# A change to a kernel

A Trainium2 kernel in raw Bass. Each change is traced through the code before it is run; then its result is given, and at the end why.

## The inputs

From the reference program:

~~~python
kernel_name = 'mk_xattn_ffn_d1_seqx_r2_c2380f'
_drawn_inputs = setup_inputs
def setup_inputs(seed: int=0):
    np.random.seed(seed)
    _w = jnp.asarray
    def _rec_inputs():
        import jax
        import jax.numpy as jnp
        _rk = jax.random.key(seed)
        x = -0.0003929 + 0.9999 * jax.random.normal(jax.random.fold_in(_rk, 1), (8, 512, 2048), jnp.float32)
        _lenS = 512 - jax.random.randint(jax.random.fold_in(_rk, 7), (8,), 0, max(1, 512 // 4) + 1, jnp.int32)
        _lenS2 = 512 - jax.random.randint(jax.random.fold_in(_rk, 8), (8,), 0, max(1, 512 // 4) + 1, jnp.int32)
        _ctx_4096P = jax.random.normal(jax.random.fold_in(_rk, 11), (8, 16, 2048), jnp.float32)
        _ctx_4096c = jax.random.dirichlet(jax.random.fold_in(_rk, 511), 0.3 * jnp.ones((16,), jnp.float32), (8, 512))
        _ctx_4096t = jnp.einsum('bsk,bkd->bsd', _ctx_4096c, _ctx_4096P)
        _ctx_4096t = _ctx_4096t * jax.lax.rsqrt(jnp.mean(jnp.square(_ctx_4096t)) + 1e-12) * 0.953939
        ctx_4096 = 2.81802e-05 + 1.00001 * (_ctx_4096t + 0.3 * jax.random.normal(jax.random.fold_in(_rk, 611), (8, 512, 2048), jnp.float32))
        return (x, ctx_4096)
    x, ctx_4096 = _rec_inputs()
    def _L0_xattn_setup():
        import jax, jax.numpy as jnp
        import numpy as np
        EMB_DIM = 256
        HEADS = 8
        key = jax.random.key(seed)
        kq, kk, kv = jax.random.split(key, 3)
        B, C, N = (8, EMB_DIM, 2048)
        q = jax.random.normal(kq, (B, C, N), dtype=jnp.float32)
        k = jax.random.normal(kk, (B, C, N), dtype=jnp.float32)
        v = jax.random.normal(kv, (B, C, N), dtype=jnp.float32)
        return {'q': q, 'k': k, 'v': v}
    _L0_xattn_all = _L0_xattn_setup()
    _L0_xattn_in = {k: v for k, v in _L0_xattn_all.items() if k in ()}
    del _L0_xattn_all
    def _L0_ffn_setup():
        import jax, jax.numpy as jnp
        import numpy as np
        LORA_SCALE = 16.0 / jnp.sqrt(16.0)
        TOP_K = 2
        key = jax.random.key(seed)
        k1, k2, k3, k4 = jax.random.split(key, 4)
        B_, S, D, O, E, R = (4, 1024, 2048, 2048, 4, 16)
        x = jax.random.normal(k1, (B_, S, D), dtype=jnp.float32)
        router_w = jax.random.normal(k2, (E, D), dtype=jnp.float32) * 0.02
        A = jax.random.normal(k3, (E, R, D), dtype=jnp.float32) * 0.02
        B = jax.random.normal(k4, (O,), dtype=jnp.float32)
        B = jax.random.normal(k4, (E, O, R), dtype=jnp.float32) * 0.02
        return {'x': x, 'router_w': router_w, 'A': A, 'B': B}
    _L0_ffn_all = _L0_ffn_setup()
    _L0_ffn_in = {k: v for k, v in _L0_ffn_all.items() if k in ('router_w', 'A', 'B')}
    del _L0_ffn_all
    return {'x': x, 'ctx_4096': ctx_4096, 'L0_ffn_router_w': _L0_ffn_in['router_w'], 'L0_ffn_A': _L0_ffn_in['A'], 'L0_ffn_B': _L0_ffn_in['B']}
def setup_inputs(seed=0):
    import zlib
    import numpy as np
    out = dict(_drawn_inputs(seed))
    spreads = {}
    factors = {}
    for name, (base, spread) in spreads.items():
        noise = np.random.default_rng([zlib.crc32(name.encode()), seed]).standard_normal(out[name].shape)
        drawn = base * np.exp(spread * noise) if base else spread * noise
        out[name] = jnp.asarray(drawn.astype(out[name].dtype))
    for name, factor in factors.items():
        out[name] = (out[name] * factor).astype(out[name].dtype)
    return out
~~~

## The kernel

This version passes the check below. Parts that the changes do not touch are left out, as marked.

~~~python
from contextlib import ExitStack
import concourse.bass as bass
from concourse import mybir
P = 128
ALU = mybir.AluOpType
ACT = mybir.ActivationFunctionType
AX = mybir.AxisListType
F32 = mybir.dt.float32
F32R = mybir.dt.float32r
BF16 = mybir.dt.bfloat16
EPS = 1e-5
LORA_SCALE = 4.0
RING = 4
G = 4
CH = 4
DH = 64
class Tile:
# ... lines 18 to 22 left out
        return Tile(self.turn, self.c - n)
    def count(self, per_tile, more=0):
        return self.turn * (4 * per_tile) + (self.c * per_tile + more)
    def uses(self, by=1):
        return self.turn * by + (self.c // RING) * by
    @property
    def slot(self):
        return self.c % RING
    @property
    def par(self):
        return self.c % 2
    def live(self, tiles):
        return not isinstance(self.turn, int) or 0 <= 4 * self.turn + self.c < tiles
def after(eng, sem, value):
    if not isinstance(value, int) or value > 0:
        eng.wait_ge(sem, value)
def run_slots(nc, eng, first, last, loop_first, loop_last, body):
    turns = (loop_last - loop_first + 1) // 4
    for s in range(first, loop_first):
        body(Tile(0, s))
    with eng.Fori(0, turns) as turn:
        for j in range(4):
            body(Tile(turn, loop_first + j))
    for s in range(loop_first + 4 * turns, last + 1):
        body(Tile(0, s))
def xattn_lora_moe_kernel(nc, x, ctx_in, router_w, A, B, out):
    NB, C, N = x.shape
    E, R, _ = A.shape
    ER = E * R
    NT = NB * C // P
    NCH = N // P
    W = N // G
    NQ = 96
    assert NCH == G * CH and ER == 64 and ER + E <= NQ and W == 512 and P == 2 * DH
    x_rows = x.rearrange("b c n -> (b c) n")
    ctx_rows = ctx_in.rearrange("b c n -> (b c) n")
    out_rows = out.rearrange("b c n -> (b c) n")
    with ExitStack() as stack:
        def sb(name, shape, dt=F32):
            return stack.enter_context(nc.sbuf_tensor(name, shape, dt))
        def bank(name, shape=(P, 512)):
            return stack.enter_context(nc.psum_tensor(name, list(shape), F32))
        def sem(name):
            return stack.enter_context(nc.semaphore(name))
        ctx_sb = sb("ctx_sb", [P, RING, N])
        x_sb = sb("x_sb", [P, RING, N])
        x1_sb = sb("x1_sb", [P, RING, N])
        q_sb = sb("q_sb", [P, 2, N])
        vT = sb("vT", [P, 2, CH, P + 2])
        ekT = sb("ekT", [P, 2, CH, P])
# ... lines 73 to 79 stand in the diff
        bn_parts = sb("bn_parts", [P, RING, G, 6])
        bn_out = sb("bn_out", [P, RING, 2])
        var1e = sb("var1e", [P, RING])
        rstd1 = sb("rstd1", [P, RING])
        nbias1 = sb("nbias1", [P, RING])
        rz = sb("rz", [P, RING])
        x1_sums = sb("x1_sums", [P, RING, G])
        x1_sum = sb("x1_sum", [P, RING])
        negmean2 = sb("negmean2", [P, RING])
        x1_sq = sb("x1_sq", [P, RING, G])
        var2 = sb("var2", [P, RING])
        var2e = sb("var2e", [P, RING])
        rstd2 = sb("rstd2", [P, RING])
        cen = sb("cen", [P, NQ])
        lmax = sb("lmax", [P, 1])
        lbias = sb("lbias", [P, 1])
        beats = sb("beats", [P, E, 2 * E])
        beats_m = sb("beats_m", [P, E, 2 * E])
        rank = sb("rank", [P, E])
        gexp = sb("gexp", [P, E])
        gsel = sb("gsel", [P, E])
        gsum = sb("gsum", [P, 1])
        grec = sb("grec", [P, 1])
        gscale = sb("gscale", [P, 1])
        mid = sb("mid", [P, ER])
        mid_hl = sb("mid_hl", [P, 2, ER], F32R)
        midT = sb("midT", [P, P], F32R)
        ident = sb("ident", [P, P])
        minus_half = sb("minus_half", [P, 1])
        ones = sb("ones", [P, P])
        order_mask = sb("order_mask", [P, E, 2 * E])
        w_rows = sb("w_rows", [NQ, N])
        wT = sb("wT", [P, NCH, NQ])
        w_sums = sb("w_sums", [P, NQ])
        b_rows = sb("b_rows", [P, E, NCH, R])
        b_twice = sb("b_twice", [P, NCH, 2, E, R])
        b_hi = sb("b_hi", [P, N], F32R)
        b_lo = sb("b_lo", [P, N], F32R)
        ctxT_ps = bank("ctxT_ps")
        attn_ps = bank("attn_ps")
        x1T_ps = bank("x1T_ps")
        delta_ps = bank("delta_ps")
        kv_ps = bank("kv_ps")
        raw_ps = bank("raw_ps")
        num_ps = bank("num_ps", (P, 2, 512))
        ctx_landed = [sem(f"ctx_landed{i}") for i in range(RING)]
        x_landed = [sem(f"x_landed{i}") for i in range(RING)]
        out_stored = [sem(f"out_stored{i}") for i in range(RING)]
        w_landed = sem("w_landed")
        r_landed = sem("r_landed")
        b_landed = [sem(f"b_landed{e}") for e in range(E)]
# ... lines 131 to 144 left out
        num_done = sem("num_done")
        attn_done = sem("attn_done")
        x1T_done = sem("x1T_done")
        raw_done = sem("raw_done")
        midT_done = sem("midT_done")
# ... lines 150 to 153 left out
        squares_made = sem("squares_made")
        gexp_made = sem("gexp_made")
# ... lines 156 to 158 left out
        bn_parts_made = sem("bn_parts_made")
# ... lines 160 to 163 left out
        rz_made = sem("rz_made")
        kv_copied = sem("kv_copied")
        rden_made = sem("rden_made")
        attnT_made = sem("attnT_made")
        x1_made = sem("x1_made")
        x1_sum_made = sem("x1_sum_made")
        negmean2_made = sem("negmean2_made")
        var2_made = sem("var2_made")
        var2e_made = sem("var2e_made")
        rstd2_made = sem("rstd2_made")
        cen_made = sem("cen_made")
        lmax_made = sem("lmax_made")
        lbias_made = sem("lbias_made")
        beats_made = sem("beats_made")
        beats_masked = sem("beats_masked")
        rank_made = sem("rank_made")
        gsel_made = sem("gsel_made")
        grec_made = sem("grec_made")
        gscale_made = sem("gscale_made")
        mid_made = sem("mid_made")
        mid_hi_made = sem("mid_hi_made")
        mid_lo_made = sem("mid_lo_made")
        out_made = sem("out_made")
        ctx_shifted = sem("ctx_shifted")
        def cols(g):
            return slice(g * W, (g + 1) * W)
        POOL_CONSTS = 8 + 2 * (E - 1)
        block = stack.enter_context(nc.Block())
        @block.sync
        def _(sp):
            def load_ctx(t):
                sp.dma_start(ctx_sb[:, t.slot, :], ctx_rows[bass.ts(t.count(1), P), :]).then_inc(ctx_landed[t.slot], 16)
            def load_x(t):
                sp.dma_start(x_sb[:, t.slot, :], x_rows[bass.ts(t.count(1), P), :]).then_inc(x_landed[t.slot], 16)
            load_ctx(Tile(0, 0))
            load_x(Tile(0, 0))
            sp.dma_start(w_rows[0:ER, :], A.rearrange("e r n -> (e r) n")).then_inc(w_landed, 16)
            sp.wait_ge(w_pad, 1)
            sp.dma_start(w_rows[ER:ER + E, :], router_w).then_inc(r_landed, 16)
            load_ctx(Tile(0, 1))
            load_x(Tile(0, 1))
            for e in range(E):
                sp.dma_start(b_rows[:, e, :, :], B[e].rearrange("(p j) r -> p j r", j=NCH)).then_inc(b_landed[e], 16)
            for t in (2, 3):
                load_ctx(Tile(0, t))
                load_x(Tile(0, t))
            def slot(s):
                if (s + 4).live(NT):
                    if s.live(NT):
                        after(sp, ctxT_done, s.count(G, G))
                    load_ctx(s + 4)
# ... lines 215 to 225 stand in the diff
        def _(pool):
            pool.memset(ident[:], 0.0).then_inc(ident_zeroed, 1)
            pool.wait_ge(ident_zeroed, 1)
            pool.affine_select(out=ident[:], in_=ident[:], compare_op=ALU.not_equal, fill=1.0, base=0,
                               pattern=[[-1, P]], channel_multiplier=1).then_inc(ident_made, 1)
            pool.wait_ge(ident_made, 1)
            order = order_mask
            fills = [(ones[:], 1.0), (vT[:, 0, :, P:P + 2], 1.0), (vT[:, 1, :, P:P + 2], 1.0), (kv_bd[:], 0.0),
                     (minus_half[:], -0.5), (order[:], 0.0)]
            fills += [(kv_bd[h * DH:(h + 1) * DH, :, h * (DH + 1) + DH:h * (DH + 1) + DH + 1], 1.0) for h in range(2)]
            fills += [(order[:, e, e + 1:E], 1.0) for e in range(E - 1)]
            fills += [(order[:, e, E:E + e], 1.0) for e in range(1, E)]
            assert len(fills) == POOL_CONSTS
            for n, (what, value) in enumerate(fills):
                if n >= 1:
                    pool.wait_ge(pool_consts, n)
                pool.memset(what, value).then_inc(pool_consts, 1)
            def root(t, var, rstd, ready, made):
                if t.live(NT):
                    after(pool, ready, t.count(1, 1))
                    pool.tensor_tensor(rstd[:, t.slot:t.slot + 1], var[:, t.slot:t.slot + 1], minus_half[:],
                                       ALU.pow).then_inc(made, 1)
            def slot(s):
                root(s - 3, var2e, rstd2, var2e_made, rstd2_made)
                t = s + 1
                if t.live(NT):
                    after(pool, kmax_made, t.count(1, 1))
                    pool.tensor_tensor(ctx_sb[:, t.slot, :], ctx_sb[:, t.slot, :],
                                       kmax[:, t.slot:t.slot + 1].to_broadcast([P, N]),
                                       ALU.subtract).then_inc(ctx_shifted, 1)
                root(s + 1, var1e, rstd1, var1e_made, rstd1_made)
            run_slots(nc, pool, -1, NT + 2, 4, NT - 2, slot)
        @block.tensor
        def _(pe):
            pe.wait_ge(ident_made, 1)
            pe.wait_ge(w_landed, 16)
            pe.wait_ge(r_landed, 16)
            for g in range(G):
                if g >= 1:
                    pe.wait_ge(wT_copied, g)
                for j in range(CH):
                    c = g * CH + j
                    mm = pe.transpose(x1T_ps[:, j * NQ:(j + 1) * NQ], w_rows[:, c * P:(c + 1) * P], ident[0:NQ, 0:NQ])
                mm.then_inc(wT_turned, 1)
            pe.wait_ge(pool_consts, POOL_CONSTS)
            pe.wait_ge(wT_copied, G)
            for c in range(NCH):
                mm = pe.matmul(raw_ps[:, 0:NQ], ones[:], wT[:, c, :], start=(c == 0), stop=(c == NCH - 1))
            mm.then_inc(w_summed, 1)
            def turn_b():
                pe.wait_ge(b_twice_made, 2)
                for g in range(G):
                    if g >= 1:
                        pe.wait_ge(b_lo_made, g)
                    for j in range(CH):
                        mm = pe.transpose(delta_ps[:, j * P:(j + 1) * P],
                                          b_twice[:, g * CH + j, :, :, :].rearrange("p d e r -> p (d e r)"), ident[:])
                    mm.then_inc(b_turned, 1)
            def turn_ctx(t, g):
                if not t.live(NT):
# ... lines 286 to 289 left out
                for j in range(CH):
                    c = g * CH + j
                    mm = pe.transpose(ctxT_ps[:, j * P:(j + 1) * P], ctx_sb[:, t.slot, c * P:(c + 1) * P], ident[:])
                mm.then_inc(ctxT_done, 1)
            def kv(t, g):
                if not t.live(NT):
                    return
                if g == 0:
                    after(pe, kv_copied, t.count(2))
                after(pe, kvT_made, t.count(2 * G, 2 * g + 2))
                for j in range(CH):
                    mm = pe.matmul(kv_ps[:, 0:P + 2], ekT[:, g % 2, j, :], vT[:, g % 2, j, :],
                                   start=(g == 0 and j == 0), stop=(g == G - 1 and j == CH - 1))
                mm.then_inc(kv_done, 1)
            def numerator(t, g):
                if not t.live(NT):
                    return
                if g == 0:
                    after(pe, kv_copied, t.count(2, 2))
                after(pe, q_made, t.count(G, g + 1))
                after(pe, attnT_made, t.count(G, g))
                for j in range(CH):
                    c = g * CH + j
                    at = (j % 2) * 2 * (DH + 1)
                    mm = pe.matmul(num_ps[:, j // 2, at:at + 2 * (DH + 1)], q_sb[:, t.par, c * P:(c + 1) * P],
                                   kv_bd[:, t.par, :], start=True, stop=True)
                mm.then_inc(num_done, 1)
            def turn_attn(t, g):
                if not t.live(NT):
                    return
                after(pe, attnT_made, t.count(G, g + 1))
                after(pe, x1_made, t.count(G, g))
                for j in range(CH):
                    mm = pe.transpose(attn_ps[:, j * P:(j + 1) * P], attnT[:, g % 2, j, :], ident[:])
                mm.then_inc(attn_done, 1)
            def turn_x1(t, g):
                if not t.live(NT):
                    return
                after(pe, x1_made, t.count(G, g + 1))
                after(pe, x1T_copied, t.count(G, g))
                for j in range(CH):
                    c = g * CH + j
                    mm = pe.transpose(x1T_ps[:, j * P:(j + 1) * P], x1_sb[:, t.slot, c * P:(c + 1) * P], ident[:])
                mm.then_inc(x1T_done, 1)
            def project(t, g):
                if not t.live(NT):
                    return
                if g == 0:
                    after(pe, cen_made, t.count(1))
                after(pe, x1T_copied, t.count(G, g + 1))
                for j in range(CH):
                    mm = pe.matmul(raw_ps[:, 0:NQ], x1T[:, g % 2, j, :], wT[:, g * CH + j, :],
                                   start=(g == 0 and j == 0), stop=(g == G - 1 and j == CH - 1))
                mm.then_inc(raw_done, 1)
            def turn_mid(t):
                if not t.live(NT):
                    return
                after(pe, mid_lo_made, t.count(1, 1))
                after(pe, out_made, t.count(G))
                pe.transpose(delta_ps[:, 0:P], mid_hl[:].rearrange("p d m -> p (d m)").bitcast(F32),
                             ident[:]).then_inc(midT_done, 1)
            def delta(t, g):
                if not t.live(NT):
                    return
                after(pe, midT_copied, t.count(1, 1))
                after(pe, out_made, t.count(G, g))
                pe.matmul(delta_ps[:], midT[:], b_hi[:, cols(g)], start=True, stop=False)
                pe.matmul(delta_ps[:], midT[:], b_lo[:, cols(g)], start=False, stop=True).then_inc(delta_done, 1)
            def slot(s):
                if isinstance(s.turn, int) and s.c == 1:
                    turn_b()
                if isinstance(s.turn, int) and s.c == 3:
                    pe.wait_ge(b_lo_made, G)
                for g in range(G):
                    turn_ctx(s, g)
                    if g >= 1:
                        kv(s, g - 1)
                    turn_x1(s - 2, g)
# ... lines 368 to 384 stand in the diff
                act.wait_ge(wT_turned, g + 1)
                act.activation(wT[:, g * CH:(g + 1) * CH, :],
                               x1T_ps[:, 0:CH * NQ].rearrange("p (j w) -> p j w", j=CH), ACT.Copy).then_inc(wT_copied, 1)
            act.wait_ge(w_summed, 1)
            act.activation(w_sums[:], raw_ps[:, 0:NQ], ACT.Copy).then_inc(w_sums_copied, 1)
            def b_parts():
                for g in range(G):
                    act.wait_ge(b_turned, g + 1)
                    act.activation(b_hi[:].rearrange("k (p j) -> k j p", j=NCH)[:, g * CH:(g + 1) * CH, :],
                                   delta_ps[:].rearrange("k (j p) -> k j p", j=CH), ACT.Copy).then_inc(b_hi_made, 1)
            def transposed_ctx(t, g):
                if not t.live(NT):
                    return
                after(act, ctxT_done, t.count(G, g + 1))
                after(act, kv_done, t.count(G, g - 1))
                act.activation(vT[:, g % 2, :, 0:P], ctxT_ps[:].rearrange("p (j c) -> p j c", j=CH),
                               ACT.Copy).then_inc(kvT_made, 1)
                act.activation(ekT[:, g % 2, :, :], ctxT_ps[:].rearrange("p (j c) -> p j c", j=CH),
                               ACT.Exp).then_inc(kvT_made, 1)
            def query(t, g):
                if not t.live(NT):
                    return
                if g == 0:
                    after(act, nbias1_made, t.count(1, 1))
                after(act, num_done, (t - 2).count(G, g + 1))
                act.activation(q_sb[:, t.par, cols(g)], x_sb[:, t.slot, cols(g)], ACT.Exp,
                               bias=nbias1[:, t.slot:t.slot + 1],
                               scale=rstd1[:, t.slot:t.slot + 1]).then_inc(q_made, 1)
            def copy_x1T(t, g):
                if not t.live(NT):
                    return
                after(act, x1T_done, t.count(G, g + 1))
                after(act, raw_done, t.count(G, g - 1))
                act.activation(x1T[:, g % 2, :, :], x1T_ps[:].rearrange("p (j c) -> p j c", j=CH),
                               ACT.Copy).then_inc(x1T_copied, 1)
            def square(t, g):
                if not t.live(NT):
                    return
                if g == 0:
                    after(act, negmean2_made, t.count(1, 1))
                after(act, squares_made, t.count(G, g - 1))
# ... lines 426 to 431 stand in the diff
                after(act, lbias_made, t.count(1, 1))
                act.activation(gexp[:], cen[:, ER:ER + E], ACT.Exp, bias=lbias[:, 0:1],
                               scale=rstd2[:, t.slot:t.slot + 1]).then_inc(gexp_made, 1)
            def copy_midT(t):
                if not t.live(NT):
                    return
                after(act, midT_done, t.count(1, 1))
                after(act, delta_done, t.count(G))
                act.activation(midT[:], delta_ps[:, 0:P], ACT.Copy).then_inc(midT_copied, 1)
            def slot(s):
                if isinstance(s.turn, int) and s.c == 1:
# ... lines 443 to 455 stand in the diff
        def _(dve):
            def b_twice_parts():
                for e in range(E):
                    dve.wait_ge(b_landed[e], 16)
                for d in range(2):
                    dve.tensor_copy(b_twice[:, :, d, :, :], b_rows[:].rearrange("p e j r -> p j e r")).then_inc(b_twice_made, 1)
            def b_low():
                for g in range(G):
                    dve.wait_ge(b_hi_made, g + 1)
                    hi = b_hi[:].rearrange("k (p j) -> k j p", j=NCH)[:, g * CH:(g + 1) * CH, :]
                    lo = b_lo[:].rearrange("k (p j) -> k j p", j=NCH)[:, g * CH:(g + 1) * CH, :]
                    dve.tensor_tensor(lo, delta_ps[:].rearrange("k (j p) -> k j p", j=CH), hi,
                                      ALU.subtract).then_inc(b_lo_made, 1)
            def max_part(t, g):
                if not t.live(NT):
                    return
                if g == 0:
                    after(dve, ctx_landed[t.slot], t.uses(16) + 16)
# ... lines 474 to 479 stand in the diff
                dve.tensor_reduce(kmax[:, t.slot:t.slot + 1], kmax_parts[:, t.slot, :], AX.X,
                                  ALU.max).then_inc(kmax_made, 1)
            def bn_part(t, g):
                if not t.live(NT):
                    return
                if g == 0:
                    after(dve, x_landed[t.slot], t.uses(16) + 16)
                dve.bn_stats(bn_parts[:, t.slot, g, :], x_sb[:, t.slot, cols(g)]).then_inc(bn_parts_made, 1)
            def ln1(t, step):
                if not t.live(NT):
                    return
                i = t.slot
                if step == 0:
                    dve.bn_aggr(bn_out[:, i, :], bn_parts[:, i, :, :].rearrange("p g s -> p (g s)")).then_inc(bn_made, 1)
                if step == 1:
                    after(dve, bn_made, t.count(1, 1))
                    dve.tensor_scalar(var1e[:, i:i + 1], bn_out[:, i, 1:2], EPS, None, ALU.add).then_inc(var1e_made, 1)
                if step == 2:
                    after(dve, rstd1_made, t.count(1, 1))
                    dve.tensor_scalar(nbias1[:, i:i + 1], bn_out[:, i, 0:1], rstd1[:, i:i + 1], -1.0, ALU.mult,
                                      ALU.mult).then_inc(nbias1_made, 1)
            def kv_recip(t):
                if not t.live(NT):
# ... lines 503 to 528 stand in the diff
                    return
                if g == 0:
                    after(dve, out_stored[t.slot], t.uses(16))
                after(dve, attn_done, t.count(G, g + 1))
                dve.scalar_tensor_tensor(out=x1_sb[:, t.slot, cols(g)], in0=attn_ps[:], scalar=kmax[:, t.slot:t.slot + 1],
                                         in1=x_sb[:, t.slot, cols(g)], op0=ALU.add, op1=ALU.add,
                                         accum_out=x1_sums[:, t.slot, g:g + 1]).then_inc(x1_made, 1)
            def mean2(t, step):
                if not t.live(NT):
                    return
                i = t.slot
                if step == 0:
                    after(dve, x1_made, t.count(G, G))
                    dve.tensor_reduce(x1_sum[:, i:i + 1], x1_sums[:, i, :], AX.X, ALU.add).then_inc(x1_sum_made, 1)
                if step == 1:
# ... lines 544 to 598 stand in the diff
                after(dve, delta_done, t.count(G, g + 1))
                dve.tensor_tensor(x1_sb[:, t.slot, cols(g)], delta_ps[:], x1_sb[:, t.slot, cols(g)],
                                  ALU.add).then_inc(out_made, 1)
            def slot(s):
# ... lines 603 to 638 stand in the diff
    import numpy as _np
    import concourse.bacc as _bacc
    from concourse import mybir as _mybir
    from concourse.bass_utils import run_bass_kernel_spmd as _run
    nc = _bacc.Bacc("TRN2", target_bir_lowering=False, num_devices=1)
    arrays, args = {}, []
    for name in _INS:
        a = _np.ascontiguousarray(inputs[name])
        arrays[f"in_{name}_dram"] = a
        args.append(nc.dram_tensor(f"in_{name}_dram", a.shape, _mybir.dt.from_np(a.dtype), kind="ExternalInput").ap())
    for i, (shape, dtype) in enumerate(_OUTS):
        dt = _mybir.dt.from_np(_np.dtype(dtype))
        args.append(nc.dram_tensor(f"out_{i}_dram", shape, dt, kind="ExternalOutput").ap())
    xattn_lora_moe_kernel(nc, *args)
    r = _run(nc, [arrays], core_ids=[0])
    return r.results[0]["out_0_dram"]
~~~

## The check

Each version is built for the chip and then run in the instruction-level simulator with its race detector on. The run must end, and the outputs must be finite and agree with the reference within bounds. A version can fail by a data race, a semaphore race, a deadlock, NaN or inf, wrong values, a read of memory that it has not written, or a refusal by the build. The simulator fills memory that was never written with NaN and refuses most reads of bytes that still belong to an earlier tile.

## Change 1, to the kernel above

~~~diff
--- before.py
+++ after.py
@@ -73,7 +73,7 @@
         attnT = sb("attnT", [P, 2, CH, P])
         x1T = sb("x1T", [P, 2, CH, P])
         kv_bd = sb("kv_bd", [P, 2, 2 * (DH + 1)])
-        rden = sb("rden", [P, 2, 2 * CH])
+        rden = sb("rden", [P, 2, CH])
         junk = sb("junk", [P, 2, W], BF16)
         kmax_parts = sb("kmax_parts", [P, RING, G])
         kmax = sb("kmax", [P, RING])
@@ -215,11 +215,11 @@
                 if (s + 3).live(NT) and (s - 1).live(NT):
                     after(sp, x1_made, (s - 1).count(G, G))
                     load_x(s + 3)
-                if (s - 3).live(NT):
-                    t = s - 3
+                if (s - 4).live(NT):
+                    t = s - 4
                     after(sp, out_made, t.count(G, G))
                     sp.dma_start(out_rows[bass.ts(t.count(1), P), :], x1_sb[:, t.slot, :]).then_inc(out_stored[t.slot], 16)
-            run_slots(nc, sp, 0, NT + 2, 4, NT - 5, slot)
+            run_slots(nc, sp, 0, NT + 3, 4, NT - 5, slot)
             for i in range(RING):
                 sp.wait_ge(out_stored[i], 16 * (NT // RING))
         @block.gpsimd
@@ -368,17 +368,19 @@
                     if g >= 1:
                         project(s - 2, g - 1)
                         turn_attn(s - 1, g - 1)
-                    if g == 1:
+                    else:
+                        delta(s - 4, G - 1)
+                    if g == 2:
                         turn_mid(s - 3)
                     numerator(s - 1, g)
-                    if g >= 1:
-                        delta(s - 3, g - 1)
+                    if g >= 2:
+                        delta(s - 3, g - 2)
                 kv(s, G - 1)
                 project(s - 2, G - 1)
                 turn_attn(s - 1, G - 1)
-                delta(s - 3, G - 1)
+                delta(s - 3, G - 2)
             pe.wait_ge(w_sums_copied, 1)
-            run_slots(nc, pe, 0, NT + 2, 4, NT - 1, slot)
+            run_slots(nc, pe, 0, NT + 3, 4, NT - 1, slot)
         @block.scalar
         def _(act):
             for g in range(G):
@@ -426,6 +428,15 @@
                 act.activation(junk[:, g % 2, :], x1_sb[:, t.slot, cols(g)], ACT.Square,
                                bias=negmean2[:, t.slot:t.slot + 1],
                                accum_out=x1_sq[:, t.slot, g:g + 1]).then_inc(squares_made, 1)
+            def copy_kv(t):
+                if not t.live(NT):
+                    return
+                after(act, rz_made, t.count(1, 1))
+                after(act, num_done, (t - 1).count(G))
+                for h in range(2):
+                    rows = slice(h * DH, (h + 1) * DH)
+                    act.activation(kv_bd[rows, t.par, h * (DH + 1):h * (DH + 1) + DH], kv_ps[rows, h * DH:(h + 1) * DH],
+                                   ACT.Copy, scale=rz[rows, t.slot:t.slot + 1]).then_inc(kv_copied, 1)
             def gate_exp(t):
                 if not t.live(NT):
                     return
@@ -443,13 +454,14 @@
                     b_parts()
                 for g in range(G):
                     transposed_ctx(s, g)
+                    copy_x1T(s - 2, g)
+                    if g == 2:
+                        copy_midT(s - 3)
+                    query(s, g)
                     if g == 0:
                         gate_exp(s - 3)
-                    copy_x1T(s - 2, g)
-                    if g == 1:
-                        copy_midT(s - 3)
-                    query(s, g)
                     square(s - 2, g)
+                copy_kv(s)
             act.wait_ge(pool_consts, POOL_CONSTS)
             run_slots(nc, act, 0, NT + 2, 4, NT - 1, slot)
         @block.vector
@@ -474,6 +486,8 @@
                 dve.tensor_reduce(kmax_parts[:, t.slot, g:g + 1], ctx_sb[:, t.slot, cols(g)], AX.X,
                                   ALU.max).then_inc(kmax_parts_made, 1)
             def max_whole(t):
+                if (t - 1).live(NT):
+                    after(dve, bn_parts_made, (t - 1).count(G, G))
                 if not t.live(NT):
                     return
                 after(dve, kmax_parts_made, t.count(G, G))
@@ -503,26 +517,19 @@
                     return
                 after(dve, kv_done, t.count(G, G))
                 dve.reciprocal(rz[:, t.slot:t.slot + 1], kv_ps[:, P:P + 1]).then_inc(rz_made, 1)
-            def copy_kv(t):
-                if not t.live(NT):
-                    return
-                after(dve, rz_made, t.count(1, 1))
-                after(dve, num_done, (t - 1).count(G))
-                for h in range(2):
-                    rows = slice(h * DH, (h + 1) * DH)
-                    dve.tensor_scalar(kv_bd[rows, t.par, h * (DH + 1):h * (DH + 1) + DH], kv_ps[rows, h * DH:(h + 1) * DH],
-                                      rz[rows, t.slot:t.slot + 1], None, ALU.mult).then_inc(kv_copied, 1)
+            heads = num_ps[:, :, 0:4 * (DH + 1)].rearrange("p b (k w) -> p b k w", w=DH + 1)
+            def den_recip(t, g):
+                if not t.live(NT):
+                    return
+                after(dve, num_done, t.count(G, g + 1))
+                dve.reciprocal(rden[:], heads[:, :, :, DH]).then_inc(rden_made, 1)
             def normalise(t, g):
                 if not t.live(NT):
                     return
-                heads = num_ps[:, :, 0:4 * (DH + 1)].rearrange("p b (k w) -> p b k w", w=DH + 1)
-                after(dve, num_done, t.count(G, g + 1))
-                dve.reciprocal(rden[:, :, 0:CH], heads[:, :, :, DH]).then_inc(rden_made, 1)
                 after(dve, rden_made, t.count(G, g + 1))
                 after(dve, attn_done, t.count(G, g - 1))
                 dve.tensor_tensor(attnT[:, g % 2, :, :].rearrange("p (b j) (h d) -> p b (j h) d", b=2, h=2),
-                                  heads[:, :, :, 0:DH],
-                                  rden[:, :, 0:CH].unsqueeze(3).to_broadcast([P, 2, CH, DH]),
+                                  heads[:, :, :, 0:DH], rden[:].unsqueeze(3).to_broadcast([P, 2, CH, DH]),
                                   ALU.mult).then_inc(attnT_made, 1)
             def add_x(t, g):
                 if not t.live(NT):
@@ -544,55 +551,67 @@
                     after(dve, x1_sum_made, t.count(1, 1))
                     dve.tensor_scalar(negmean2[:, i:i + 1], x1_sum[:, i:i + 1], -1.0 / N, None,
                                       ALU.mult).then_inc(negmean2_made, 1)
-            def gates_in(t):
+            def gate(t, step):
                 if not t.live(NT):
                     return
                 i = t.slot
                 lg = cen[:, ER:ER + E]
-                after(dve, squares_made, t.count(G, G))
-                dve.tensor_reduce(var2[:, i:i + 1], x1_sq[:, i, :], AX.X, ALU.add).then_inc(var2_made, 1)
-                after(dve, raw_done, t.count(G, G))
-                dve.scalar_tensor_tensor(out=cen[:], in0=w_sums[:], scalar=negmean2[:, i:i + 1], in1=raw_ps[:, 0:NQ],
-                                         op0=ALU.mult, op1=ALU.add).then_inc(cen_made, 1)
-                after(dve, var2_made, t.count(1, 1))
-                dve.tensor_scalar(var2e[:, i:i + 1], var2[:, i:i + 1], 1.0 / N, EPS, ALU.mult,
-                                  ALU.add).then_inc(var2e_made, 1)
-                after(dve, cen_made, t.count(1, 1))
-                dve.tensor_reduce(lmax[:], lg, AX.X, ALU.max).then_inc(lmax_made, 1)
                 them = lg.unsqueeze(1).to_broadcast([P, E, E])
                 it = lg.unsqueeze(2).to_broadcast([P, E, E])
-                dve.tensor_tensor(beats[:, :, 0:E], them, it, ALU.is_gt).then_inc(beats_made, 1)
-                after(dve, rstd2_made, t.count(1, 1))
-                after(dve, lmax_made, t.count(1, 1))
-                dve.tensor_scalar(lbias[:], lmax[:], rstd2[:, i:i + 1], -1.0, ALU.mult, ALU.mult).then_inc(lbias_made, 1)
-                dve.tensor_tensor(beats[:, :, E:2 * E], them, it, ALU.is_ge).then_inc(beats_made, 1)
-                after(dve, beats_made, t.count(2, 2))
-                dve.tensor_tensor(beats_m[:], beats[:], order_mask[:], ALU.mult).then_inc(beats_masked, 1)
-                after(dve, beats_masked, t.count(1, 1))
-                dve.tensor_reduce(rank[:], beats_m[:], AX.X, ALU.add).then_inc(rank_made, 1)
-            def gates_out(t):
-                if not t.live(NT):
-                    return
-                i = t.slot
-                after(dve, rank_made, t.count(1, 1))
-                after(dve, gexp_made, t.count(1, 1))
-                dve.scalar_tensor_tensor(out=gsel[:], in0=rank[:], scalar=2.0, in1=gexp[:], op0=ALU.is_lt,
-                                         op1=ALU.mult, accum_out=gsum[:]).then_inc(gsel_made, 1)
-                after(dve, gsel_made, t.count(1, 1))
-                dve.reciprocal(grec[:], gsum[:]).then_inc(grec_made, 1)
-                after(dve, grec_made, t.count(1, 1))
-                dve.tensor_scalar(gscale[:], grec[:], rstd2[:, i:i + 1], LORA_SCALE, ALU.mult,
-                                  ALU.mult).then_inc(gscale_made, 1)
-                after(dve, gscale_made, t.count(1, 1))
-                dve.scalar_tensor_tensor(out=mid[:].rearrange("p (e r) -> p e r", e=E),
-                                         in0=cen[:, 0:ER].rearrange("p (e r) -> p e r", e=E), scalar=gscale[:, 0:1],
-                                         in1=gsel[:].unsqueeze(2).to_broadcast([P, E, R]),
-                                         op0=ALU.mult, op1=ALU.mult).then_inc(mid_made, 1)
-                after(dve, mid_made, t.count(1, 1))
-                after(dve, midT_done, t.count(1))
-                dve.tensor_copy(mid_hl[:, 0, :], mid[:]).then_inc(mid_hi_made, 1)
-                after(dve, mid_hi_made, t.count(1, 1))
-                dve.tensor_tensor(mid_hl[:, 1, :], mid[:], mid_hl[:, 0, :], ALU.subtract).then_inc(mid_lo_made, 1)
+                if step == "variance sum":
+                    after(dve, squares_made, t.count(G, G))
+                    dve.tensor_reduce(var2[:, i:i + 1], x1_sq[:, i, :], AX.X, ALU.add).then_inc(var2_made, 1)
+                if step == "centre":
+                    after(dve, raw_done, t.count(G, G))
+                    dve.scalar_tensor_tensor(out=cen[:], in0=w_sums[:], scalar=negmean2[:, i:i + 1],
+                                             in1=raw_ps[:, 0:NQ], op0=ALU.mult, op1=ALU.add).then_inc(cen_made, 1)
+                if step == "variance":
+                    after(dve, var2_made, t.count(1, 1))
+                    dve.tensor_scalar(var2e[:, i:i + 1], var2[:, i:i + 1], 1.0 / N, EPS, ALU.mult,
+                                      ALU.add).then_inc(var2e_made, 1)
+                if step == "logit maximum":
+                    after(dve, cen_made, t.count(1, 1))
+                    dve.tensor_reduce(lmax[:], lg, AX.X, ALU.max).then_inc(lmax_made, 1)
+                if step == "greater":
+                    dve.tensor_tensor(beats[:, :, 0:E], them, it, ALU.is_gt).then_inc(beats_made, 1)
+                if step == "logit bias":
+                    after(dve, rstd2_made, t.count(1, 1))
+                    after(dve, lmax_made, t.count(1, 1))
+                    dve.tensor_scalar(lbias[:], lmax[:], rstd2[:, i:i + 1], -1.0, ALU.mult,
+                                      ALU.mult).then_inc(lbias_made, 1)
+                if step == "greater or equal":
+                    dve.tensor_tensor(beats[:, :, E:2 * E], them, it, ALU.is_ge).then_inc(beats_made, 1)
+                if step == "mask":
+                    after(dve, beats_made, t.count(2, 2))
+                    dve.tensor_tensor(beats_m[:], beats[:], order_mask[:], ALU.mult).then_inc(beats_masked, 1)
+                if step == "rank":
+                    after(dve, beats_masked, t.count(1, 1))
+                    dve.tensor_reduce(rank[:], beats_m[:], AX.X, ALU.add).then_inc(rank_made, 1)
+                if step == "select":
+                    after(dve, rank_made, t.count(1, 1))
+                    after(dve, gexp_made, t.count(1, 1))
+                    dve.scalar_tensor_tensor(out=gsel[:], in0=rank[:], scalar=2.0, in1=gexp[:], op0=ALU.is_lt,
+                                             op1=ALU.mult, accum_out=gsum[:]).then_inc(gsel_made, 1)
+                if step == "over sum":
+                    after(dve, gsel_made, t.count(1, 1))
+                    dve.reciprocal(grec[:], gsum[:]).then_inc(grec_made, 1)
+                if step == "scale":
+                    after(dve, grec_made, t.count(1, 1))
+                    dve.tensor_scalar(gscale[:], grec[:], rstd2[:, i:i + 1], LORA_SCALE, ALU.mult,
+                                      ALU.mult).then_inc(gscale_made, 1)
+                if step == "middle":
+                    after(dve, gscale_made, t.count(1, 1))
+                    dve.scalar_tensor_tensor(out=mid[:].rearrange("p (e r) -> p e r", e=E),
+                                             in0=cen[:, 0:ER].rearrange("p (e r) -> p e r", e=E),
+                                             scalar=gscale[:, 0:1], in1=gsel[:].unsqueeze(2).to_broadcast([P, E, R]),
+                                             op0=ALU.mult, op1=ALU.mult).then_inc(mid_made, 1)
+                if step == "high part":
+                    after(dve, mid_made, t.count(1, 1))
+                    after(dve, midT_done, t.count(1))
+                    dve.tensor_copy(mid_hl[:, 0, :], mid[:]).then_inc(mid_hi_made, 1)
+                if step == "low part":
+                    after(dve, mid_hi_made, t.count(1, 1))
+                    dve.tensor_tensor(mid_hl[:, 1, :], mid[:], mid_hl[:, 0, :], ALU.subtract).then_inc(mid_lo_made, 1)
             def add_delta(t, g):
                 if not t.live(NT):
                     return
@@ -603,36 +622,58 @@
                 early = isinstance(s.turn, int)
                 if early and s.c == 1:
                     b_low()
-                for g in range(G):
-                    if g == 0:
-                        gates_in(s - 3)
-                    normalise(s - 1, g)
-                    if g == 0:
-                        gates_out(s - 3)
-                    if g >= 1:
-                        add_x(s - 1, g - 1)
-                    max_part(s + 2, g)
-                    bn_part(s + 1, g)
-                    if g >= 1:
-                        add_delta(s - 3, g - 1)
+                gate(s - 3, "variance sum")
+                gate(s - 3, "centre")
+                ln1(s, 2)
+                add_delta(s - 4, G - 1)
+                gate(s - 3, "variance")
+                gate(s - 3, "logit maximum")
+                gate(s - 3, "greater")
+                den_recip(s - 1, 0)
+                max_part(s + 2, 0)
+                normalise(s - 1, 0)
+                gate(s - 3, "logit bias")
+                gate(s - 3, "greater or equal")
+                bn_part(s + 1, 0)
+                gate(s - 3, "mask")
+                add_x(s - 1, 0)
+                gate(s - 3, "rank")
+                den_recip(s - 1, 1)
+                max_part(s + 2, 1)
+                gate(s - 3, "select")
+                normalise(s - 1, 1)
+                gate(s - 3, "over sum")
+                bn_part(s + 1, 1)
+                gate(s - 3, "scale")
+                add_x(s - 1, 1)
+                gate(s - 3, "middle")
+                den_recip(s - 1, 2)
+                gate(s - 3, "high part")
+                normalise(s - 1, 2)
+                gate(s - 3, "low part")
+                max_part(s + 2, 2)
+                bn_part(s + 1, 2)
+                add_x(s - 1, 2)
+                den_recip(s - 1, 3)
+                add_delta(s - 3, 0)
+                normalise(s - 1, 3)
+                max_part(s + 2, 3)
+                bn_part(s + 1, 3)
+                add_delta(s - 3, 1)
                 kv_recip(s)
-                if (s + 1).live(NT):
-                    after(dve, bn_parts_made, (s + 1).count(G, G))
                 max_whole(s + 2)
+                add_x(s - 1, 3)
                 ln1(s + 1, 0)
-                copy_kv(s)
+                mean2(s - 1, 0)
+                add_delta(s - 3, 2)
+                mean2(s - 1, 1)
                 ln1(s + 1, 1)
-                add_x(s - 1, G - 1)
-                mean2(s - 1, 0)
-                add_delta(s - 3, G - 1)
-                mean2(s - 1, 1)
-                ln1(s + 1, 2)
                 if early and s.c == -1:
                     b_twice_parts()
                     dve.wait_ge(pool_consts, POOL_CONSTS)
                     dve.wait_ge(w_sums_copied, 1)
             dve.memset(w_rows[ER:NQ, :], 0.0).then_inc(w_pad, 1)
-            run_slots(nc, dve, -2, NT + 2, 5, NT - 3, slot)
+            run_slots(nc, dve, -2, NT + 3, 5, NT - 3, slot)
 _INS = ["x", "ctx_4096", "L0_ffn_router_w", "L0_ffn_A", "L0_ffn_B"]
 _OUTS = [((8, 512, 2048), "float32")]
 def kernel(**inputs):
~~~

### Trace

1. Diff, hunk by hunk.
- `rden` shrinks from [P, 2, 8] to [P, 2, 4].
- sync: the store of tile t moves from slot t+3 to slot t+4, and the last slot is NT+3.
- tensor: `delta(s-4, 3)` is added at g=0. `turn_mid(s-3)` moves from g=1 to g=2. `delta(s-3, g-2)` runs at g=2 and 3, and `delta(s-3, 2)` after the loop. This touches delta_ps, midT_done, delta_done. The last slot is NT+3.
- scalar: `copy_kv` arrives (kv_ps, kv_bd, rz, kv_copied). `copy_midT` moves to g=2, and `gate_exp` goes after `query`.
- vector, `max_whole`: it now holds the bn_parts_made wait.
- vector: `copy_kv` is gone, and `normalise` is split into `den_recip` and `normalise`.
- vector: the gates become single `gate` steps.
- vector, slot body: a flat new order, last slot NT+3.

2. Sizes. The input is (8, 512, 2048), so NT = 8*512/128 = 32. `rden` only shrinks. `heads[:, :, :, DH]` is [P, 2, 4], and `rden[:]` has that shape. The broadcast to [P, 2, 4, 64] matches `heads[:, :, :, 0:DH]`.

3. Is delta complete per tile on the tensor queue? For tile t: slot t+3 gives g=0 (loop g=2), g=1 (loop g=3) and g=2 (after the loop), and slot t+4 gives g=3. `add_delta` on vector has 0, 1, 2 in slot t+3 and 3 in slot t+4. Each `delta(t, g)` waits `out_made >= 4t+g`, supplied for g >= 1 by `add_delta(t, g-1)`. For tile 31, g=3 falls in slot 35 = NT+3, which both ranges include.

4. Is delta_ps safe for `turn_mid(t)`? It waits `after(pe, out_made, t.count(G))`, which is 4t, so `add_delta(t-1, 3)` has finished its read. That add stands near the top of vector slot t+3, and its producer `delta(s-4, 3)` stands at tensor g=0, before `turn_mid`. The waits close it.

5. `copy_kv` on scalar. It waits `rz_made >= t+1` and `num_done >= 4(t-1)`. The kv_bd half t%2 was last read by `numerator(t-2, 3)`, which brings num_done to 4(t-1). The next writer of kv_ps, `kv(t+1, 0)`, waits `kv_copied >= 2(t+1)`, and both halves must increment to reach it. The vector reciprocal reads the same bank, but its increment is the rz_made that scalar waits on. Scalar reads PSUM and writes fp32 in SBUF with a [64, 1] scale, and input, output and scale rows agree; this is legal. The ones in kv_bd come before `act.wait_ge(pool_consts, POOL_CONSTS)`.

6. Can single-buffered `rden` be overwritten early? `den_recip(t, g+1)` waits `num_done >= 4t+g+2`. `numerator(t, g+1)` waits `attnT_made >= 4t+g+1`, the completion of `normalise(t, g)`, which read rden. So it is ordered.

7. `ln1(s, 2)` moved to the next slot. It waits `rstd1_made >= s+1`, made by gpsimd in its slot s-1 from var1e, written at the end of vector slot s-1. Scalar's `query(s, 0)` waits `nbias1_made >= s+1`, near the top of vector slot s. For s=0 vector slot 0 supplies it. `kmax`: `max_whole(s+2)` writes column (s+2)%4, while the following `add_x(s-1, 3)` reads (s-1)%4, another column; its last reader was `add_x(s-2, 3)` one slot before.

8. Store move. `add_x(t+4, 0)` in vector slot t+5 waits `out_stored` for the store of tile t. Sync reaches it in slot t+4, after `x1_made` of tile t+3, whose last part is in vector slot t+4. `add_delta(t, 3)` is early in that slot. No cycle is found here.

9. Tensor against vector order at `turn_mid`. Question: is `mid_lo_made` reachable when the tensor queue stands at `turn_mid(s-3)`? Take s=3, the first live trip, t=0. Tensor, at g=2, issues in order `turn_ctx(3, 2)`, `kv(3, 1)`, `turn_x1(1, 2)`, `project(1, 1)`, `turn_attn(2, 1)`, then
`if g == 2: turn_mid(s - 3)`, and only then `numerator(s - 1, g)` = `numerator(2, 2)`.
`turn_mid(0)` waits `after(pe, mid_lo_made, t.count(1, 1))`, value 1.

10. Vector slot 3 has in order: `gate(0, "middle")`, `den_recip(2, 2)`, `gate(0, "high part")`, `normalise(2, 2)`, `gate(0, "low part")`. `den_recip(2, 2)` waits `after(dve, num_done, t.count(G, g + 1))` = 4*2+3 = 11. Numerators increment once per call: tiles 0 and 1 give 8, `numerator(2, 0)` gives 9 and `numerator(2, 1)` gives 10. The eleventh increment belongs to `numerator(2, 2)`, which stands behind `turn_mid(0)` on tensor.

11. Does another line break the circle? `mid_lo_made` has one increment, in the "low part" step, and vector cannot pass the earlier `den_recip(2, 2)`. `num_done` has one increment, in `numerator`. A wait on an engine queue blocks the instructions behind it; the tensor queue's reordering, as the Trainium skill's TensorE page states it, only pulls weight loads ahead, with matmuls kept in program order. Neither wait is skipped: slot 3 is a static trip with tile 0 live, and 1 and 11 are positive. Before the change, every gate step including the low part stood in g=0 after `normalise(s-1, 0)`, which needed only `numerator(s-1, 0)`, already issued before `turn_mid` at g=1.

12. Does execution get as far as slot 3, g=2? Vector's "variance sum" and "centre" for tile 0 need squares_made 4 and raw_done 4, supplied in scalar and tensor slot 2. "select" needs gexp, made by scalar at g=0 after `query(3, 0)`, which needs the early `ln1(3, 2)`. "logit bias" needs rstd2 from gpsimd slot 3, whose input var2e is made earlier in vector slot 3. `turn_attn(2, 1)` needs `normalise(2, 1)`, which needs only num_done 10. All can proceed, so both engines arrive at the circular wait. If some earlier wait stalled instead, it would still be a hang.

13. Weighing. Steps 5 to 8 show no race in the slots that run first. The circle between `turn_mid(0)` (mid_lo_made >= 1) and `den_recip(2, 2)` (num_done >= 11) is certain on every schedule, in slot 3. The forecast is a deadlock.

Verdict before the run: it deadlocks (chance of passing: 2 in 100).

### Result

The version deadlocked.

~~~text
DeadlockException: Deadlock detected!
simulate(): machine quiescent with 14 timeline(s) still parked — deadlock:
  Core 0: PE waits for DVE, DVE waits for PE.
  The program has branches, so an instruction said to be still to come may never run.
  Core 0: PE is stuck at I-765 (Matmult, kernel.py:349): mid_lo_made (Sem172) is 0 and must be >= 1. DVE I-2520 (TensorTensor, kernel.py:614) would add 1, but comes 4 instructions after I-2513, where DVE is stuck; 11 more instructions would add to it.
  Core 0: DVE is stuck at I-2513 (Reciprocal, kernel.py:525): num_done (Sem132) is 10 and must be >= 11. PE I-771 (Matmult, kernel.py:314) would add 1, but comes 5 instructions after I-765, where PE is stuck; 21 more instru
~~~

## Trying a fix

Steps 9 to 11 found this fault: PE is stuck in `turn_mid(0)` with mid_lo_made 0 of 1, DVE in `den_recip(2, 2)` with num_done 10 of 11. `numerator(s - 1, 2)` must be issued before `turn_mid(s - 3)`; swapping them keeps the new vector order.

~~~diff
--- before.py
+++ after.py
@@ -371,7 +371,7 @@
                     else:
                         delta(s - 4, G - 1)
+                    numerator(s - 1, g)
                     if g == 2:
                         turn_mid(s - 3)
-                    numerator(s - 1, g)
                     if g >= 2:
                         delta(s - 3, g - 2)
~~~

`numerator(2, 2)` needs only attnT_made 10, from `normalise(2, 1)`, which vector completes before `den_recip(2, 2)`. Vector then reaches the low part, and `turn_mid(0)` can run before `delta(0, 0)` and scalar's `copy_midT(0)`. No wait or buffer changes. A later circle could have been hidden, but the orders at g=3, after the loop and in slot 35 fit together. Left-out waits remain a small risk. Chance of passing: 91 in 100.

The patched version passed the check.

The run confirms that the swap cures the fault: the order completes without a circle (the patched version was not run on a chip). The forecast's "needs only attnT_made 10" is false: `numerator(2, 2)` also waits for `q_made` >= 11, which scalar's `query(2, 2)` supplied in slot 2. `turn_mid` now also stands behind that call's waits; the vector order stays whole, and is the other place to mend.

## Why change 1 failed

The deciding rule comes from the code: a wait must not depend on an increment queued behind a second wait that itself needs work queued behind the first. Before the change, `gates_out` held the low part at g=0, so it needed no numerator behind `turn_mid`. A chip would hang too (not run): the Trainium skill calls VectorE's queue strict FIFO and lets TensorE pull only weight loads ahead of matmuls, and both stalls are semaphore waits.

The trace in hindsight. The trace's forecast of a deadlock was right, and the pass of the patched version bears out its cause. Steps 9 and 10 decided it.

Step 11 is false in "every gate step including the low part stood in g=0 after `normalise(s-1, 0)`": `gates_in(s - 3)` stood before that call and only `gates_out(s - 3)` after it. The low part is in `gates_out`, so the comparison holds. Its "needed only `numerator(s-1, 0)`" is also too narrow: that `normalise` waited as well for its own `rden_made` and for `attn_done` >= 4(s-1)-1, which `turn_attn(s-2, 2)` had already supplied in tensor slot s-1.

Step 12 is false in "which needs only num_done 10": `normalise(2, 1)` also waits for `rden_made` >= 10 and `attn_done` >= 8. It also leaves out that `turn_attn(2, 1)` waits for `x1_made` >= 9, met by `add_x(2, 0)`. None of these blocks. The first result settles step 12's doubt, since both engines did reach the circle.

To carry over. When work is interleaved more finely on two in-order queues, write both orders for one slot side by side, and check that everything queued before an increment needs nothing that stands behind the wait for that increment on the other queue.
